# A change to a kernel

A Trainium2 kernel in raw Bass. Each change is traced through the code before it is run; then its result is given, and at the end why.

## The inputs

From the reference program:

~~~python
kernel_name = 'mk_xattn_ffn_d1_seqx_r4_3cdfb0'
~~~

The reference program's inputs, by name, type and shape:

~~~text
x: float32 [128, 128, 256]
ctx_1024: float32 [128, 128, 256]
L0_xattn_Wq: float32 [256, 256]
L0_xattn_bq: float32 [256]
L0_xattn_Wk: float32 [256, 256]
L0_xattn_bk: float32 [256]
L0_xattn_Wv: float32 [256, 256]
L0_xattn_bv: float32 [256]
L0_xattn_Wo: float32 [256, 256]
L0_xattn_bo: float32 [256]
L0_ffn_W1: float32 [256, 128]
L0_ffn_b1: float32 [128]
L0_ffn_W2: float32 [128, 8]
L0_ffn_b2: float32 [8]
L0_ffn_expert_W: float32 [8, 256, 256]
L0_ffn_expert_b: float32 [8, 256]
~~~

## The kernel

This version passes the check below. Parts that the changes do not touch are left out, as marked.

~~~python
import concourse.bass as bass
from concourse import mybir
from contextlib import ExitStack
F32 = mybir.dt.float32
F32R = mybir.dt.float32r
BF16 = mybir.dt.bfloat16
U32 = mybir.dt.uint32
I32 = mybir.dt.int32
ALU = mybir.AluOpType
ACT = mybir.ActivationFunctionType
def build(nc, x, ctx, wq, bq, wk, bk, wv, bv, wo, bo, w1, b1, w2, b2, we, be, out):
    TILES, P, D = x.shape
    KC = D // P
    E = we.shape[0]
    FF = w1.shape[1]
    C = 32
    NCH = P // C
    PAIRS = D // C
    HD = C // 2
    EPS = 1e-5
    TOKENS = TILES * P
    CAP = TOKENS + P
    SPARE = E * CAP
    ROW = D + 4
    MEAN, RSTD, TOKEN = D, D + 2, D + 3
    NOBODY = 1 << 20
    SLOTS = TILES + E
    STAGES = 5
    RING = 8
    WEIGHTS = 16 * (4 + E + 3 + 6)
    POOL_MADE = 18
    MADE = KC + 8
    FILL_STEPS = E + 4 + 3 * (E - 1) + 4
    with ExitStack() as stack:
        def sb(name, shape, dt=F32):
            return stack.enter_context(nc.sbuf_tensor(name, shape, dt))
        def bank(name):
            return stack.enter_context(nc.psum_tensor(name, [P, 512], F32))
        def sem(name):
            return stack.enter_context(nc.semaphore(name))
        buckets = nc.dram_tensor("buckets", (SPARE + P, ROW), F32, kind="Internal").ap()
        ident = sb("ident", [P, P])
        tri = sb("tri", [P, P])
        before = sb("before", [P, P], BF16)
        ones = sb("ones", [P, P], BF16)
        chunk_mask = sb("chunk_mask", [P, 2 * PAIRS, C])
# ... lines 47 to 56 left out
        bias_qkv = sb("bias_qkv", [P, 3 * D])
        bias_o = sb("bias_o", [P, D])
        bias_1 = sb("bias_1", [FF, 1])
# ... lines 60 to 72 left out
        w1_sb = sb("w1_sb", [P, KC, FF])
        w2_sb = sb("w2_sb", [FF, E])
        x_in = sb("x_in", [P, 2, D])
        ctx_in = sb("ctx_in", [P, 2, D])
        st1 = sb("st1", [P, 6])
        mv1 = sb("mv1", [P, 2])
        ve1 = sb("ve1", [P, 1])
        rstd1 = sb("rstd1", [P, 1])
        xn = sb("xn", [P, D])
        xc_hi = sb("xc_hi", [P, 2 * D], F32R)
        xc_lo = sb("xc_lo", [P, 2 * D], F32R)
        qk = sb("qk", [P, 2 * D])
        v = sb("v", [P, 2, D])
        qk_exp = sb("qk_exp", [P, 2 * D])
        qk_pos = sb("qk_pos", [P, 2 * D])
        qkp = sb("qkp", [P, 2 * D])
        qkT = sb("qkT", [P, 2, PAIRS, C])
        qsel = sb("qsel", [P, 2, PAIRS, 2, C])
        state = sb("state", [P, PAIRS, C])
        scores = sb("scores", [P, PAIRS, 2, C])
# ... lines 93 to 96 left out
        rz = sb("rz", [P, D])
        res0 = sb("res0", [P, PAIRS, C])
        resT = sb("resT", [P, PAIRS, C])
        res = sb("res", [P, D])
        att = sb("att", [P, D])
# ... lines 102 to 104 left out
        row = sb("row", [P, 2, ROW])
        st2 = sb("st2", [P, 6])
        ve2 = sb("ve2", [P, 1])
        x2n = sb("x2n", [P, D])
        x2_f = sb("x2_f", [P, D])
        hT = sb("hT", [FF, P])
# ... lines 111 to 137 left out
        b_xc = bank("b_xc")
        b_qk = bank("b_qk")
        b_v = bank("b_v")
        b_sc = bank("b_sc")
        b_st = bank("b_st")
        b_y = bank("b_y")
        b_z = bank("b_z")
# ... lines 145 to 155 left out
        s_mv1 = sem("s_mv1")
# ... lines 157 to 160 left out
        s_t1 = sem("s_t1")
        s_xch = sem("s_xch")
        s_xcl = sem("s_xcl")
        s_qk = sem("s_qk")
        s_v = sem("s_v")
        s_qkb = sem("s_qkb")
        s_vb = sem("s_vb")
        s_exp = sem("s_exp")
        s_qkp = sem("s_qkp")
        s_qkT = sem("s_qkT")
        s_qsel = sem("s_qsel")
        s_states = sem("s_states")
        s_sc = sem("s_sc")
        s_z = sem("s_z")
        s_state = sem("s_state")
        s_scores = sem("s_scores")
# ... lines 177 to 179 left out
        s_rz = sem("s_rz")
        s_o = sem("s_o")
        s_res0 = sem("s_res0")
        s_resT = sem("s_resT")
        s_res = sem("s_res")
        s_att = sem("s_att")
        s_attT = sem("s_attT")
# ... lines 187 to 189 left out
        s_x1s = sem("s_x1s")
        s_st2 = sem("s_st2")
        s_mv2 = sem("s_mv2")
        s_ve2 = sem("s_ve2")
        s_rstd2 = sem("s_rstd2")
        s_token = sem("s_token")
        s_x2n = sem("s_x2n")
# ... lines 197 to 199 left out
        s_hT = sem("s_hT")
        s_lgp = sem("s_lgp")
        s_pick = sem("s_pick")
        s_hot = sem("s_hot")
        s_ranked = sem("s_ranked")
        s_rank = sem("s_rank")
# ... lines 206 to 219 left out
        def n(t, per=1, k=0):
            i, d = t
            return 2 * per * i + per * d + k
        def half(t):
            i, d = t
            return i + d // 2
        def slot(t):
            return t[1] % 2
        def schedule(eng, step):
            def one(i, u, live):
                step(*((i, u - k) if live(k) else None for k in range(STAGES)))
            lead = STAGES + STAGES % 2
            for j in range(lead):
                one(j // 2, j % 2, lambda k: j - k >= 0)
            with eng.Fori(lead // 2, TILES // 2, 1) as i:
                for u in range(2):
                    one(i, u, lambda k: True)
            for j in range(TILES, TILES + STAGES - 1):
                one(j // 2, j % 2, lambda k: j - k < TILES)
        def tile_no(t):
            return 2 * t[0] + t[1] if isinstance(t[0], int) else TILES
        def of(dram, t):
            return dram.rearrange("(i u) p n -> i u p n", u=2)[bass.ds(half(t), 1), slot(t), :, :]\
                .rearrange("o p n -> (o p) n")
        def m(t, per=1, k=0):
            i, d = t
            return RING * per * i + per * d + k
        def turn(t):
            i, d = t
            return i + d // RING
        def slot_schedule(eng, step):
            for j in range(RING):
                step(*((0, j - k) if j - k >= 0 else None for k in range(3)))
            with eng.Fori(1, SLOTS // RING, 1) as i:
                for u in range(RING):
                    step(*((i, u - k) for k in range(3)))
            for j in range(SLOTS, SLOTS + 2):
                step(*((j // RING, j % RING - k) if j - k < SLOTS else None for k in range(3)))
        def slot_no_of(t):
            return RING * t[0] + t[1] if isinstance(t[0], int) else SLOTS
# ... lines 260 to 277 left out
            def step(norm, project, attend, merge, route):
                if norm:
                    if tile_no(norm) >= 2:
                        sp.wait_ge(s_xb, n(norm, k=-1))
                        sp.wait_ge(s_xn, n(norm, k=-1))
                    sp.dma_start(x_in[:, slot(norm), :], of(x, norm)).then_inc(s_x[slot(norm)], 16)
                    if tile_no(norm) >= 2:
                        sp.wait_ge(s_t1, n(norm, k=-1))
                    sp.dma_start(ctx_in[:, slot(norm), :], of(ctx, norm)).then_inc(s_ctx[slot(norm)], 16)
# ... lines 287 to 292 left out
            def slot_step(load, transpose, multiply):
                if load:
                    r = load[1] % RING
                    first_row = sp.value_load(row_of[0:1, bass.ds(m(load), 1)], min_val=0, max_val=SPARE)
                    if slot_no_of(load) >= RING:
                        sp.wait_ge(s_outs[r], 16 * turn(load))
                    sp.dma_start(rows2[:, r, :], buckets[bass.ds(first_row, P), :]).then_inc(s_rows2[r], 16)
            slot_schedule(sp, slot_step)
        @block.gpsimd
        def _(pool):
            pool.memset(ident[:, :], 0.0).then_inc(s_const, 1)
            pool.memset(tri[:, :], 1.0).then_inc(s_const, 1)
            pool.memset(before[:, :], 1.0).then_inc(s_const, 1)
# ... lines 306 to 311 left out
            pool.iota(iota8[:, :], pattern=[[1, E]], base=0, channel_multiplier=0,
                      allow_small_or_imprecise_dtypes=True).then_inc(s_const, 1)
            pool.iota(tokens[:, :], pattern=[[P, TILES]], base=0, channel_multiplier=1).then_inc(s_const, 1)
            pool.iota(pad_at[:, :], pattern=[[CAP, E]], base=0, channel_multiplier=1,
                      allow_small_or_imprecise_dtypes=True).then_inc(s_const, 1)
            pool.iota(multiples[:, :], pattern=[[P, TILES]], base=0, channel_multiplier=0,
                      allow_small_or_imprecise_dtypes=True).then_inc(s_const, 1)
            pool.iota(slot_no[:, :], pattern=[[1, SLOTS]], base=0, channel_multiplier=0,
                      allow_small_or_imprecise_dtypes=True).then_inc(s_const, 1)
            pool.wait_ge(s_const, 14)
            pool.affine_select(out=ident[:, :], in_=ident[:, :], compare_op=ALU.not_equal, fill=1.0,
# ... lines 323 to 329 left out
            def step(norm, project, attend, merge, route):
                if norm:
                    pool.wait_ge(s_mv1, n(norm, k=1))
                    pool.tensor_tensor(ve1[:, :], mv1[:, 1:2], eps_col[:, :], ALU.add).then_inc(s_ve1, 1)
                    pool.wait_ge(s_ve1, n(norm, k=1))
                    pool.tensor_tensor(rstd1[:, :], ve1[:, :], neg_half[:, :], ALU.pow).then_inc(s_rstd1, 1)
                if attend:
                    pool.wait_ge(s_zinv, n(attend, k=1))
                    pool.tensor_tensor(z_prod[:, :], z[:, :], z_inv[:, :], ALU.mult).then_inc(s_zprod, 1)
                if project:
                    if tile_no(project) >= 2:
                        pool.wait_ge(s_x1s, n(project, k=-1))
                    pool.wait_ge(s_x[slot(project)], 16 * half(project) + 16)
                    pool.tensor_tensor(xb[:, slot(project), :], x_in[:, slot(project), :], bias_o[:, :],
                                       ALU.add).then_inc(s_xb, 1)
                if merge:
                    pool.wait_ge(s_mv2, n(merge, k=1))
                    pool.tensor_tensor(ve2[:, :], row[:, slot(merge), MEAN + 1:MEAN + 2], eps_col[:, :],
                                       ALU.add).then_inc(s_ve2, 1)
                    pool.wait_ge(s_ve2, n(merge, k=1))
                    pool.tensor_tensor(row[:, slot(merge), RSTD:RSTD + 1], ve2[:, :], neg_half[:, :],
                                       ALU.pow).then_inc(s_rstd2, 1)
                    pool.tensor_copy(row[:, slot(merge), TOKEN:TOKEN + 1].bitcast(U32),
                                     tokens[:, bass.ds(n(merge), 1)]).then_inc(s_token, 1)
                if route:
                    pool.wait_ge(s_place, n(route, k=1))
                    pool.wait_ge(s_token, n(route, k=1))
                    pool.tensor_tensor(onehots[:, :], onehots[:, :], onehot[:, :], ALU.add).then_inc(s_hots, 1)
                    pool.indirect_dma_start(buckets, bass.IndirectOffsetOnAxis(place[:, slot(route):slot(route) + 1], 0),
                                            row[:, slot(route), :], None).then_inc(s_bucket[slot(route)], 16)
                if attend:
                    pool.wait_ge(s_res, n(attend, k=1))
                    pool.wait_ge(s_rz, n(attend, k=1))
                    pool.tensor_tensor(att[:, :], res[:, :], rz[:, :], ALU.mult).then_inc(s_att, 1)
            schedule(pool, step)
            pool.wait_ge(s_count, 3)
            for e in range(E):
                pool.indirect_dma_start(buckets, bass.IndirectOffsetOnAxis(pad_place[:, e:e + 1], 0),
                                        pad_row[:, :], None).then_inc(s_pad, 16)
            def slot_step(load, transpose, multiply):
# ... lines 370 to 372 left out
                if load:
                    r = load[1] % RING
                    pool.wait_ge(s_rows2[r], 16 * turn(load) + 16)
                    pool.tensor_tensor(token[:, r:r + 1], rows2[:, r, TOKEN:TOKEN + 1].bitcast(U32), zero_u[:, :],
                                       ALU.add).then_inc(s_tok2, 1)
                if multiply:
                    r = multiply[1] % RING
# ... lines 380 to 386 left out
        def _(act):
            act.preload_act_table_set("natural_log_exp_and_others")
            act.wait_ge(s_wld, WEIGHTS)
            act.activation(wqkv_hi[:, :, :], stage_small[:, :, 0:3 * D], ACT.Copy).then_inc(s_hi, 1)
            act.activation(wo_hi[:, :, :], stage_small[:, :, 3 * D:4 * D], ACT.Copy).then_inc(s_hi, 1)
            act.activation(be_hi[:, :, :], stage_be[:, :, :], ACT.Copy).then_inc(s_hi, 1)
            for k in range(KC):
                act.activation(we_hi[:, k, :, :], stage_w[:, k, :, :], ACT.Copy).then_inc(s_hi, 1)
            act.wait_ge(s_const, POOL_MADE)
            act.activation(ones_row[:, :], tri[0:1, :], ACT.Copy).then_inc(s_hi, 1)
            act.wait_ge(s_cst, MADE)
            def step(norm, project, attend, merge, route):
                if attend:
                    act.wait_ge(s_states, n(attend, k=1))
                    act.activation(state[C:2 * C, :, :], b_st[C:2 * C, 0:D].rearrange("p (a b) -> p a b", b=C),
                                   ACT.Copy).then_inc(s_state, 1)
                    act.activation(state[2 * C:P, :, :], b_st[2 * C:P, 0:D].rearrange("p (a b) -> p a b", b=C),
                                   ACT.Copy).then_inc(s_state, 1)
                    if tile_no(attend) >= 1:
                        act.wait_ge(s_rz, n(attend))
                    act.wait_ge(s_z, n(attend, k=1))
                    act.activation(z[:, :], b_z[:, 0:D], ACT.Copy).then_inc(s_zc, 1)
                    act.activation(z_ln[:, :], b_z[:, 0:D], ACT.Ln).then_inc(s_zc, 1)
                    act.wait_ge(s_zc, n(attend, 2, 2))
                    act.activation(z_inv[:, :], z_ln[:, :], ACT.Exp, scale=-1.0).then_inc(s_zinv, 1)
                if route:
                    act.wait_ge(s_x2T, n(route, k=1))
                    act.activation(x2_f[:, :], b_z[:, 0:D], ACT.Copy).then_inc(s_x2f, 1)
                if project:
                    act.wait_ge(s_qkb, n(project, k=1))
                    act.activation(qk_exp[:, :], qk[:, :], ACT.Exp).then_inc(s_exp, 1)
                if route:
                    act.wait_ge(s_hid, n(route, k=1))
                    act.activation(hT[:, :], b_st[0:FF, 0:P], ACT.Relu, bias=bias_1[:, :]).then_inc(s_hT, 1)
                if project:
                    act.activation(qk_pos[:, :], qk[:, :], ACT.Relu).then_inc(s_exp, 1)
                if merge:
                    act.wait_ge(s_attT, n(merge, k=1))
                    act.activation(attT_hi[:, :], b_sc[:, 0:D], ACT.Copy).then_inc(s_ath, 1)
                if norm:
                    act.wait_ge(s_t1, n(norm, k=1))
                    act.activation(xc_hi[:, :], b_xc[:, :], ACT.Copy).then_inc(s_xch, 1)
                if project:
                    act.wait_ge(s_qkT, n(project, k=1))
                    for h in range(2):
                        act.activation(qsel[:, slot(project), :, h, :], qkT[:, 0, :, :], ACT.Copy,
                                       scale=head_sel[:, h:h + 1]).then_inc(s_qsel, 1)
                if attend:
                    act.wait_ge(s_o, n(attend, k=1))
                    act.activation(res0[:, :, :],
                                   b_o[:, :].rearrange("p (a h b) -> p a h b", h=2, b=C)[:, :, 0, :],
                                   ACT.Copy, scale=head_sel[:, 0:1]).then_inc(s_res0, 1)
            schedule(act, step)
            def slot_step(load, transpose, multiply):
                if transpose:
                    act.wait_ge(s_x3T, m(transpose, k=1))
                    act.activation(x3_hi[:, transpose[1] % 2, :], (b_xc, b_sc)[transpose[1] % 2][:, 0:D],
                                   ACT.Copy).then_inc(s_x3h, 1)
            slot_schedule(act, slot_step)
        @block.vector
        def _(dve):
# ... lines 448 to 451 left out
            for c in range(NCH):
                dve.memset(head_sel[C * c:C * c + HD, 0:1], 1.0)
                last = dve.memset(head_sel[C * c:C * c + HD, 1:2], 0.0)
            last.then_inc(s_cst, 1)
            dve.wait_ge(s_const, POOL_MADE)
            for c in range(NCH):
                for h in range(2 * PAIRS):
                    last = dve.tensor_copy(chunk_mask[C * c:C * c + C, h, :], tri[C * c:C * c + C, C * c:C * c + C])
            last.then_inc(s_cst, 1)
            dve.wait_ge(s_hi, KC + 4)
            dve.tensor_tensor(wqkv_lo[:, :, :], stage_small[:, :, 0:3 * D], wqkv_hi[:, :, :].bitcast(F32),
                              ALU.subtract).then_inc(s_cst, 1)
            dve.tensor_tensor(wo_lo[:, :, :], stage_small[:, :, 3 * D:4 * D], wo_hi[:, :, :].bitcast(F32),
                              ALU.subtract).then_inc(s_cst, 1)
            dve.tensor_tensor(be_lo[:, :, :], stage_be[:, :, :], be_hi[:, :, :].bitcast(F32), ALU.subtract).then_inc(s_cst, 1)
            for k in range(KC):
                dve.tensor_tensor(we_lo[:, k, :, :], stage_w[:, k, :, :], we_hi[:, k, :, :].bitcast(F32),
                                  ALU.subtract).then_inc(s_cst, 1)
            dve.wait_ge(s_cst, MADE)
            def step(norm, project, attend, merge, route):
                if norm:
                    dve.wait_ge(s_x[slot(norm)], 16 * half(norm) + 16)
                    dve.bn_stats(st1[:, :], x_in[:, slot(norm), :]).then_inc(s_st1, 1)
                    dve.wait_ge(s_st1, n(norm, k=1))
                if project:
                    dve.wait_ge(s_qk, n(project, k=1))
                    dve.tensor_tensor(qk[:, :], b_qk[:, :], bias_qkv[:, 0:2 * D], ALU.add).then_inc(s_qkb, 1)
                if norm:
                    dve.bn_aggr(mv1[:, :], st1[:, :]).then_inc(s_mv1, 1)
                if attend:
                    dve.wait_ge(s_sc, n(attend, k=1))
                    dve.tensor_tensor(scores[:, :, :, :].rearrange("p a h b -> p (a h b)"), b_sc[:, :],
                                      chunk_mask[:, :, :].rearrange("p a b -> p (a b)"), ALU.mult).then_inc(s_scores, 1)
                if norm:
                    dve.wait_ge(s_rstd1, n(norm, k=1))
                    if tile_no(norm) >= 1:
                        dve.wait_ge(s_t1, n(norm))
                    dve.tensor_scalar(xn[:, :], x_in[:, slot(norm), :], mv1[:, 0:1], rstd1[:, 0:1],
                                      ALU.subtract, ALU.mult).then_inc(s_xn, 1)
                if route:
                    dve.wait_ge(s_lgp, n(route, k=1))
                    dve.tensor_tensor(logits[:, :], b_z[:, 0:E], bias_2[:, :], ALU.add).then_inc(s_pick, 1)
                if project:
                    dve.wait_ge(s_v, n(project, k=1))
                    dve.tensor_tensor(v[:, slot(project), :], b_v[:, 0:D], bias_qkv[:, 2 * D:3 * D],
                                      ALU.add).then_inc(s_vb, 1)
                if route:
                    dve.wait_ge(s_pick, n(route, 3, 1))
                if project:
                    dve.wait_ge(s_exp, n(project, 2, 2))
                    dve.scalar_tensor_tensor(qkp[:, :], qk_exp[:, :], 1.0, qk_pos[:, :], ALU.min, ALU.add).then_inc(s_qkp, 1)
                if route:
                    dve.max(top[:, :], logits[:, :]).then_inc(s_pick, 1)
                    dve.wait_ge(s_pick, n(route, 3, 2))
                if merge:
                    dve.wait_ge(s_ath, n(merge, k=1))
                    dve.tensor_tensor(attT_lo[:, :], b_sc[:, 0:D], attT_hi[:, :].bitcast(F32), ALU.subtract).then_inc(s_atl, 1)
                if route:
                    dve.max_index(pick[:, :], top[:, :], logits[:, :]).then_inc(s_pick, 1)
                if project:
                    dve.wait_ge(s_qkp, n(project, k=1))
                    dve.transpose(qkT[:, :, :, :].rearrange("p q a b -> p (q a b)"), qkp[:, :]).then_inc(s_qkT, 1)
                if route:
                    if tile_no(route) >= 1:
                        dve.wait_ge(s_hots, n(route))
                    dve.wait_ge(s_pick, n(route, 3, 3))
                    dve.tensor_scalar(onehot[:, :], iota8[:, :], pick[:, 0:1], None, ALU.is_equal).then_inc(s_hot, 1)
                if merge:
                    dve.wait_ge(s_y, n(merge, k=1))
                    dve.wait_ge(s_xb, n(merge, k=1))
                    if tile_no(merge) >= 2:
                        dve.wait_ge(s_bucket[slot(merge)], 16 * half(merge))
                    dve.tensor_tensor(row[:, slot(merge), 0:D], b_y[:, 0:D], xb[:, slot(merge), :], ALU.add).then_inc(s_x1s, 1)
                    dve.wait_ge(s_x1s, n(merge, k=1))
                    dve.bn_stats(st2[:, :], row[:, slot(merge), 0:D]).then_inc(s_st2, 1)
                    dve.wait_ge(s_st2, n(merge, k=1))
                if norm:
                    dve.wait_ge(s_xch, n(norm, k=1))
                    dve.tensor_tensor(xc_lo[:, :], b_xc[:, :], xc_hi[:, :].bitcast(F32), ALU.subtract).then_inc(s_xcl, 1)
                if merge:
                    dve.bn_aggr(row[:, slot(merge), MEAN:MEAN + 2], st2[:, :]).then_inc(s_mv2, 1)
                if attend:
                    dve.wait_ge(s_res0, n(attend, k=1))
                    dve.scalar_tensor_tensor(resT[:, :, :],
                                             b_o[:, :].rearrange("p (a h b) -> p a h b", h=2, b=C)[:, :, 1, :],
                                             head_sel[:, 1:2], res0[:, :, :], ALU.mult, ALU.add).then_inc(s_resT, 1)
                    dve.wait_ge(s_zprod, n(attend, k=1))
                    dve.scalar_tensor_tensor(rz[:, :], z_prod[:, :], 2.0, z_inv[:, :], ALU.subtract, ALU.mult,
                                             reverse0=True).then_inc(s_rz, 1)
                    dve.wait_ge(s_resT, n(attend, k=1))
                    dve.transpose(res[:, :], resT[:, :, :].rearrange("p a b -> p (a b)")).then_inc(s_res, 1)
                if route:
                    dve.wait_ge(s_ranked, n(route, k=1))
                    dve.scalar_tensor_tensor(ranked[:, :], b_v[:, D:D + E], 1.0, onehot[:, :], ALU.mult, ALU.mult,
                                             accum_out=rank[:, :]).then_inc(s_rank, 1)
                    dve.wait_ge(s_rank, n(route, k=1))
                    dve.tensor_scalar(place[:, slot(route):slot(route) + 1], pick[:, 0:1], float(CAP), rank[:, 0:1],
                                      ALU.mult, ALU.add).then_inc(s_place, 1)
                if merge:
                    dve.wait_ge(s_rstd2, n(merge, k=1))
                    dve.tensor_scalar(x2n[:, :], row[:, slot(merge), 0:D], row[:, slot(merge), MEAN:MEAN + 1],
                                      row[:, slot(merge), RSTD:RSTD + 1], ALU.subtract, ALU.mult).then_inc(s_x2n, 1)
            schedule(dve, step)
            done = [0]
            def chain(ins):
                done[0] += 1
                ins.then_inc(s_fill, 1)
                dve.wait_ge(s_fill, done[0])
            dve.wait_ge(s_count, 1)
            dve.tensor_copy(count[:, :], b_v[:, 0:E]).then_inc(s_count, 1)
            dve.wait_ge(s_count, 2)
            dve.tensor_tensor(pad_place[:, :], count[:, :], pad_at[:, :], ALU.add).then_inc(s_count, 1)
            for e in range(E):
                chain(dve.tensor_scalar(over[:, :], multiples[:, :], count[0:1, e:e + 1], None, ALU.is_lt, ALU.add,
# ... lines 566 to 582 left out
            def slot_step(load, transpose, multiply):
                if transpose:
                    dve.wait_ge(s_x3h, m(transpose, k=1))
                    dve.tensor_tensor(x3_lo[:, transpose[1] % 2, :], (b_xc, b_sc)[transpose[1] % 2][:, 0:D],
                                      x3_hi[:, transpose[1] % 2, :].bitcast(F32), ALU.subtract).then_inc(s_x3l, 1)
                if load:
                    r = load[1] % RING
# ... lines 590 to 592 left out
                    dve.tensor_scalar(x3n[:, load[1] % 2, :], rows2[:, r, 0:D], rows2[:, r, MEAN:MEAN + 1],
                                      rows2[:, r, RSTD:RSTD + 1], ALU.subtract, ALU.mult).then_inc(s_x3n, 1)
                if multiply:
                    r = multiply[1] % RING
# ... lines 597 to 599 left out
                    dve.tensor_tensor(sums[:, r, :], (b_qk, b_v)[multiply[1] % 2][:, 0:D], rows2[:, r, 0:D],
                                      ALU.add).then_inc(s_sums, 1)
            slot_schedule(dve, slot_step)
        @block.tensor
        def _(pe):
            pe.wait_ge(s_const, POOL_MADE)
            pe.wait_ge(s_cst, MADE)
            pe.wait_ge(s_wld, WEIGHTS)
            def split_product(dst, lhs_hi, lhs_lo, rhs_hi, rhs_lo, last_of_group=True):
                parts = [(k, a, b) for k in range(KC) for a, b in
                         ((lhs_hi, rhs_hi), (lhs_hi, rhs_lo), (lhs_lo, rhs_hi))]
                for i, (k, a, b) in enumerate(parts):
                    last = pe.matmul(dst, a(k), b(k), start=(i == 0), stop=(last_of_group and i == len(parts) - 1))
                return last
            def rows(c):
                return slice(C * c, C * c + C)
            def step(norm, project, attend, merge, route):
                a = slot(attend) if attend else 0
                def score(pairs):
                    for p in pairs:
                        for c in range(NCH):
                            last = pe.matmul(b_sc[rows(c), 2 * C * p:2 * C * (p + 1)], qkT[rows(c), 1, p, :],
                                             qsel[rows(c), a, p, :, :], start=True, stop=True)
                    return last
                def attention(pairs):
                    for p in pairs:
                        for c in range(NCH):
                            last = pe.matmul(b_o[rows(c), 2 * C * p:2 * C * (p + 1)], v[rows(c), a, C * p:C * p + C],
                                             scores[rows(c), p, :, :], start=True, stop=(c == 0))
                        for c in range(1, NCH):
                            last = pe.matmul(b_o[rows(c), 2 * C * p:2 * C * (p + 1)], state[rows(c), p, :],
                                             qsel[rows(c), a, p, :, :], start=False, stop=True)
                    return last
                def project_to(dst, of_ctx, first):
                    at = D * of_ctx
                    return split_product(dst, lambda k: xc_hi[:, at + k * P:at + (k + 1) * P],
                                         lambda k: xc_lo[:, at + k * P:at + (k + 1) * P],
                                         lambda k: wqkv_hi[:, k, first:first + D], lambda k: wqkv_lo[:, k, first:first + D])
                if attend:
                    pe.wait_ge(s_qkp, n(attend, k=1))
                    pe.wait_ge(s_vb, n(attend, k=1))
                    for p in range(PAIRS):
                        for c in range(NCH - 1, 0, -1):
                            last = pe.matmul(b_st[rows(c), C * p:C * p + C], qkp[0:C * c, D + C * p:D + C * p + C],
                                             v[0:C * c, a, C * p:C * p + C], start=True, stop=True)
                    last.then_inc(s_states, 1)
                    if tile_no(attend) >= 3:
                        pe.wait_ge(s_pick, n(attend, 3, -8))
                    pe.wait_ge(s_qkT, n(attend, k=1))
                    pe.wait_ge(s_qsel, n(attend, 2, 2))
                    pe.matmul(b_z[:, 0:D], tri[:, :], qkp[:, 0:D], start=True, stop=True).then_inc(s_z, 1)
                    score(range(0, 2))
                if project:
                    pe.wait_ge(s_xcl, n(project, k=1))
                    if tile_no(project) >= 1:
                        pe.wait_ge(s_qkb, n(project))
                    project_to(b_qk[:, 0:D], 0, 0)
                if attend:
                    score(range(2, 4))
                if route:
                    pe.wait_ge(s_x2n, n(route, k=1))
                    if attend:
                        pe.wait_ge(s_zc, n(attend, 2, 2))
                    for k in range(KC):
                        last = pe.transpose(b_z[:, k * P:(k + 1) * P], x2n[:, k * P:(k + 1) * P], ident[:, :])
                    last.then_inc(s_x2T, 1)
                if project:
                    project_to(b_qk[:, D:2 * D], 1, D).then_inc(s_qk, 1)
                if attend:
                    score(range(4, PAIRS)).then_inc(s_sc, 1)
                if route:
                    pe.wait_ge(s_x2f, n(route, k=1))
                    if attend:
                        pe.wait_ge(s_state, n(attend, 2, 2))
                    for k in range(KC):
                        last = pe.matmul(b_st[0:FF, 0:P], w1_sb[:, k, :], x2_f[:, k * P:(k + 1) * P],
                                         start=(k == 0), stop=(k == KC - 1))
                    last.then_inc(s_hid, 1)
                if project:
                    if tile_no(project) >= 4:
                        pe.wait_ge(s_rank, n(project, k=-3))
                    project_to(b_v[:, 0:D], 1, 2 * D).then_inc(s_v, 1)
                if route:
                    pe.wait_ge(s_hT, n(route, k=1))
                    pe.matmul(b_z[:, 0:E], hT[:, :], w2_sb[:, :], start=True, stop=True).then_inc(s_lgp, 1)
                if attend:
                    pe.wait_ge(s_state, n(attend, 2, 2))
                    if tile_no(attend) >= 1:
                        pe.wait_ge(s_resT, n(attend))
                    pe.wait_ge(s_scores, n(attend, k=1))
                if merge:
                    pe.wait_ge(s_att, n(merge, k=1))
                    for k in range(KC):
                        last = pe.transpose(b_sc[:, k * P:(k + 1) * P], att[:, k * P:(k + 1) * P], ident[:, :])
                    last.then_inc(s_attT, 1)
                if attend:
                    attention(range(0, 2))
                if norm:
                    pe.wait_ge(s_xn, n(norm, k=1))
                    pe.wait_ge(s_ctx[slot(norm)], 16 * half(norm) + 16)
                    for k in range(KC):
                        pe.transpose(b_xc[:, k * P:(k + 1) * P], xn[:, k * P:(k + 1) * P], ident[:, :])
                    for k in range(KC):
                        last = pe.transpose(b_xc[:, D + k * P:D + (k + 1) * P],
                                            ctx_in[:, slot(norm), k * P:(k + 1) * P], ident[:, :])
                    last.then_inc(s_t1, 1)
                if attend:
                    attention(range(2, 4))
                if merge:
                    pe.wait_ge(s_atl, n(merge, k=1))
                    if tile_no(merge) >= 1:
                        pe.wait_ge(s_x1s, n(merge))
                    split_product(b_y[:, 0:D],
                                  lambda k: attT_hi[:, k * P:(k + 1) * P], lambda k: attT_lo[:, k * P:(k + 1) * P],
                                  lambda k: wo_hi[:, k, :], lambda k: wo_lo[:, k, :]).then_inc(s_y, 1)
                if attend:
                    attention(range(4, PAIRS)).then_inc(s_o, 1)
                if route:
                    pe.wait_ge(s_hot, n(route, k=1))
                    if project:
                        pe.wait_ge(s_vb, n(project, k=1))
                    if tile_no(route) >= 1:
                        pe.wait_ge(s_hots, n(route))
                    pe.matmul(b_v[:, D:D + E], before[:, :], onehot[:, :], start=True, stop=False)
                    pe.matmul(b_v[:, D:D + E], ones[:, :], onehots[:, :], start=False, stop=True).then_inc(s_ranked, 1)
            schedule(pe, step)
            pe.wait_ge(s_hots, TILES)
            pe.wait_ge(s_rank, TILES)
            pe.matmul(b_v[:, 0:E], ones[:, :], onehots[:, :], start=True, stop=True).then_inc(s_count, 1)
            pe.wait_ge(s_fill, FILL_STEPS)
            def slot_step(load, transpose, multiply):
                if transpose:
# ... lines 732 to 735 left out
                    for k in range(KC):
                        last = pe.transpose((b_xc, b_sc)[h][:, k * P:(k + 1) * P], x3n[:, h, k * P:(k + 1) * P], ident[:, :])
                    last.then_inc(s_x3T, 1)
                if multiply:
                    h = multiply[1] % 2
# ... lines 741 to 753 left out
_INS = ["x", "ctx_1024", "L0_xattn_Wq", "L0_xattn_bq", "L0_xattn_Wk", "L0_xattn_bk", "L0_xattn_Wv",
        "L0_xattn_bv", "L0_xattn_Wo", "L0_xattn_bo", "L0_ffn_W1", "L0_ffn_b1", "L0_ffn_W2", "L0_ffn_b2",
        "L0_ffn_expert_W", "L0_ffn_expert_b"]
def kernel(**inputs):
# ... lines 758 to 762 left out
    for name in _INS:
        a = np.ascontiguousarray(inputs[name])
        arrays[f"in_{name}"] = a
        args.append(nc.dram_tensor(f"in_{name}", a.shape, mybir.dt.from_np(a.dtype), kind="ExternalInput").ap())
    out = nc.dram_tensor("out", arrays["in_x"].shape, F32, kind="ExternalOutput").ap()
# ... lines 768 to 770 left out
~~~

## The check

Each version is built for the chip and then run in the instruction-level simulator with its race detector on. The run must end, and the outputs must be finite and agree with the reference within bounds. A version can fail by a data race, a semaphore race, a deadlock, NaN or inf, wrong values, a read of memory that it has not written, or a refusal by the build. The simulator fills memory that was never written with NaN and refuses most reads of bytes that still belong to an earlier tile.

## Change 1, to the kernel above

~~~diff
--- before.py
+++ after.py
@@ -79,8 +79,8 @@
         ve1 = sb("ve1", [P, 1])
         rstd1 = sb("rstd1", [P, 1])
         xn = sb("xn", [P, D])
-        xc_hi = sb("xc_hi", [P, 2 * D], F32R)
-        xc_lo = sb("xc_lo", [P, 2 * D], F32R)
+        xc_hi = sb("xc_hi", [P, 2, 2 * D], F32R)
+        xc_lo = sb("xc_lo", [P, 2, 2 * D], F32R)
         qk = sb("qk", [P, 2 * D])
         v = sb("v", [P, 2, D])
         qk_exp = sb("qk_exp", [P, 2 * D])
@@ -333,6 +333,10 @@
                     pool.tensor_tensor(ve1[:, :], mv1[:, 1:2], eps_col[:, :], ALU.add).then_inc(s_ve1, 1)
                     pool.wait_ge(s_ve1, n(norm, k=1))
                     pool.tensor_tensor(rstd1[:, :], ve1[:, :], neg_half[:, :], ALU.pow).then_inc(s_rstd1, 1)
+                if merge:
+                    pool.wait_ge(s_res, n(merge, k=1))
+                    pool.wait_ge(s_rz, n(merge, k=1))
+                    pool.tensor_tensor(att[:, :], res[:, :], rz[:, :], ALU.mult).then_inc(s_att, 1)
                 if attend:
                     pool.wait_ge(s_zinv, n(attend, k=1))
                     pool.tensor_tensor(z_prod[:, :], z[:, :], z_inv[:, :], ALU.mult).then_inc(s_zprod, 1)
@@ -357,10 +361,6 @@
                     pool.tensor_tensor(onehots[:, :], onehots[:, :], onehot[:, :], ALU.add).then_inc(s_hots, 1)
                     pool.indirect_dma_start(buckets, bass.IndirectOffsetOnAxis(place[:, slot(route):slot(route) + 1], 0),
                                             row[:, slot(route), :], None).then_inc(s_bucket[slot(route)], 16)
-                if attend:
-                    pool.wait_ge(s_res, n(attend, k=1))
-                    pool.wait_ge(s_rz, n(attend, k=1))
-                    pool.tensor_tensor(att[:, :], res[:, :], rz[:, :], ALU.mult).then_inc(s_att, 1)
             schedule(pool, step)
             pool.wait_ge(s_count, 3)
             for e in range(E):
@@ -397,11 +397,6 @@
             act.wait_ge(s_cst, MADE)
             def step(norm, project, attend, merge, route):
                 if attend:
-                    act.wait_ge(s_states, n(attend, k=1))
-                    act.activation(state[C:2 * C, :, :], b_st[C:2 * C, 0:D].rearrange("p (a b) -> p a b", b=C),
-                                   ACT.Copy).then_inc(s_state, 1)
-                    act.activation(state[2 * C:P, :, :], b_st[2 * C:P, 0:D].rearrange("p (a b) -> p a b", b=C),
-                                   ACT.Copy).then_inc(s_state, 1)
                     if tile_no(attend) >= 1:
                         act.wait_ge(s_rz, n(attend))
                     act.wait_ge(s_z, n(attend, k=1))
@@ -409,23 +404,28 @@
                     act.activation(z_ln[:, :], b_z[:, 0:D], ACT.Ln).then_inc(s_zc, 1)
                     act.wait_ge(s_zc, n(attend, 2, 2))
                     act.activation(z_inv[:, :], z_ln[:, :], ACT.Exp, scale=-1.0).then_inc(s_zinv, 1)
+                if attend:
+                    act.wait_ge(s_states, n(attend, k=1))
+                    act.activation(state[C:2 * C, :, :], b_st[C:2 * C, 0:D].rearrange("p (a b) -> p a b", b=C),
+                                   ACT.Copy).then_inc(s_state, 1)
+                    act.activation(state[2 * C:P, :, :], b_st[2 * C:P, 0:D].rearrange("p (a b) -> p a b", b=C),
+                                   ACT.Copy).then_inc(s_state, 1)
                 if route:
                     act.wait_ge(s_x2T, n(route, k=1))
                     act.activation(x2_f[:, :], b_z[:, 0:D], ACT.Copy).then_inc(s_x2f, 1)
                 if project:
                     act.wait_ge(s_qkb, n(project, k=1))
                     act.activation(qk_exp[:, :], qk[:, :], ACT.Exp).then_inc(s_exp, 1)
+                    act.activation(qk_pos[:, :], qk[:, :], ACT.Relu).then_inc(s_exp, 1)
                 if route:
                     act.wait_ge(s_hid, n(route, k=1))
-                    act.activation(hT[:, :], b_st[0:FF, 0:P], ACT.Relu, bias=bias_1[:, :]).then_inc(s_hT, 1)
-                if project:
-                    act.activation(qk_pos[:, :], qk[:, :], ACT.Relu).then_inc(s_exp, 1)
+                    act.activation(hT[:, :], b_y[0:FF, 0:P], ACT.Relu, bias=bias_1[:, :]).then_inc(s_hT, 1)
+                if norm:
+                    act.wait_ge(s_t1, n(norm, k=1))
+                    act.activation(xc_hi[:, slot(norm), :], b_xc[:, :], ACT.Copy).then_inc(s_xch, 1)
                 if merge:
                     act.wait_ge(s_attT, n(merge, k=1))
                     act.activation(attT_hi[:, :], b_sc[:, 0:D], ACT.Copy).then_inc(s_ath, 1)
-                if norm:
-                    act.wait_ge(s_t1, n(norm, k=1))
-                    act.activation(xc_hi[:, :], b_xc[:, :], ACT.Copy).then_inc(s_xch, 1)
                 if project:
                     act.wait_ge(s_qkT, n(project, k=1))
                     for h in range(2):
@@ -473,33 +473,35 @@
                     dve.wait_ge(s_x[slot(norm)], 16 * half(norm) + 16)
                     dve.bn_stats(st1[:, :], x_in[:, slot(norm), :]).then_inc(s_st1, 1)
                     dve.wait_ge(s_st1, n(norm, k=1))
+                if route:
+                    dve.wait_ge(s_rstd2, n(route, k=1))
+                    dve.tensor_scalar(x2n[:, :], row[:, slot(route), 0:D], row[:, slot(route), MEAN:MEAN + 1],
+                                      row[:, slot(route), RSTD:RSTD + 1], ALU.subtract, ALU.mult).then_inc(s_x2n, 1)
+                if norm:
+                    dve.bn_aggr(mv1[:, :], st1[:, :]).then_inc(s_mv1, 1)
                 if project:
                     dve.wait_ge(s_qk, n(project, k=1))
                     dve.tensor_tensor(qk[:, :], b_qk[:, :], bias_qkv[:, 0:2 * D], ALU.add).then_inc(s_qkb, 1)
-                if norm:
-                    dve.bn_aggr(mv1[:, :], st1[:, :]).then_inc(s_mv1, 1)
-                if attend:
-                    dve.wait_ge(s_sc, n(attend, k=1))
-                    dve.tensor_tensor(scores[:, :, :, :].rearrange("p a h b -> p (a h b)"), b_sc[:, :],
-                                      chunk_mask[:, :, :].rearrange("p a b -> p (a b)"), ALU.mult).then_inc(s_scores, 1)
                 if norm:
                     dve.wait_ge(s_rstd1, n(norm, k=1))
                     if tile_no(norm) >= 1:
                         dve.wait_ge(s_t1, n(norm))
                     dve.tensor_scalar(xn[:, :], x_in[:, slot(norm), :], mv1[:, 0:1], rstd1[:, 0:1],
                                       ALU.subtract, ALU.mult).then_inc(s_xn, 1)
+                if attend:
+                    dve.wait_ge(s_sc, n(attend, k=1))
+                    dve.tensor_tensor(scores[:, :, :, :].rearrange("p a h b -> p (a h b)"), b_sc[:, :],
+                                      chunk_mask[:, :, :].rearrange("p a b -> p (a b)"), ALU.mult).then_inc(s_scores, 1)
+                if project:
+                    dve.wait_ge(s_exp, n(project, 2, 2))
+                    dve.scalar_tensor_tensor(qkp[:, :], qk_exp[:, :], 1.0, qk_pos[:, :], ALU.min, ALU.add).then_inc(s_qkp, 1)
                 if route:
                     dve.wait_ge(s_lgp, n(route, k=1))
                     dve.tensor_tensor(logits[:, :], b_z[:, 0:E], bias_2[:, :], ALU.add).then_inc(s_pick, 1)
-                if project:
-                    dve.wait_ge(s_v, n(project, k=1))
-                    dve.tensor_tensor(v[:, slot(project), :], b_v[:, 0:D], bias_qkv[:, 2 * D:3 * D],
-                                      ALU.add).then_inc(s_vb, 1)
-                if route:
                     dve.wait_ge(s_pick, n(route, 3, 1))
                 if project:
-                    dve.wait_ge(s_exp, n(project, 2, 2))
-                    dve.scalar_tensor_tensor(qkp[:, :], qk_exp[:, :], 1.0, qk_pos[:, :], ALU.min, ALU.add).then_inc(s_qkp, 1)
+                    dve.wait_ge(s_qkp, n(project, k=1))
+                    dve.transpose(qkT[:, :, :, :].rearrange("p q a b -> p (q a b)"), qkp[:, :]).then_inc(s_qkT, 1)
                 if route:
                     dve.max(top[:, :], logits[:, :]).then_inc(s_pick, 1)
                     dve.wait_ge(s_pick, n(route, 3, 2))
@@ -508,14 +510,18 @@
                     dve.tensor_tensor(attT_lo[:, :], b_sc[:, 0:D], attT_hi[:, :].bitcast(F32), ALU.subtract).then_inc(s_atl, 1)
                 if route:
                     dve.max_index(pick[:, :], top[:, :], logits[:, :]).then_inc(s_pick, 1)
-                if project:
-                    dve.wait_ge(s_qkp, n(project, k=1))
-                    dve.transpose(qkT[:, :, :, :].rearrange("p q a b -> p (q a b)"), qkp[:, :]).then_inc(s_qkT, 1)
+                if norm:
+                    dve.wait_ge(s_xch, n(norm, k=1))
+                    dve.tensor_tensor(xc_lo[:, slot(norm), :], b_xc[:, :], xc_hi[:, slot(norm), :].bitcast(F32), ALU.subtract).then_inc(s_xcl, 1)
                 if route:
                     if tile_no(route) >= 1:
                         dve.wait_ge(s_hots, n(route))
                     dve.wait_ge(s_pick, n(route, 3, 3))
                     dve.tensor_scalar(onehot[:, :], iota8[:, :], pick[:, 0:1], None, ALU.is_equal).then_inc(s_hot, 1)
+                if project:
+                    dve.wait_ge(s_v, n(project, k=1))
+                    dve.tensor_tensor(v[:, slot(project), :], b_v[:, 0:D], bias_qkv[:, 2 * D:3 * D],
+                                      ALU.add).then_inc(s_vb, 1)
                 if merge:
                     dve.wait_ge(s_y, n(merge, k=1))
                     dve.wait_ge(s_xb, n(merge, k=1))
@@ -525,16 +531,14 @@
                     dve.wait_ge(s_x1s, n(merge, k=1))
                     dve.bn_stats(st2[:, :], row[:, slot(merge), 0:D]).then_inc(s_st2, 1)
                     dve.wait_ge(s_st2, n(merge, k=1))
-                if norm:
-                    dve.wait_ge(s_xch, n(norm, k=1))
-                    dve.tensor_tensor(xc_lo[:, :], b_xc[:, :], xc_hi[:, :].bitcast(F32), ALU.subtract).then_inc(s_xcl, 1)
-                if merge:
-                    dve.bn_aggr(row[:, slot(merge), MEAN:MEAN + 2], st2[:, :]).then_inc(s_mv2, 1)
                 if attend:
                     dve.wait_ge(s_res0, n(attend, k=1))
                     dve.scalar_tensor_tensor(resT[:, :, :],
                                              b_o[:, :].rearrange("p (a h b) -> p a h b", h=2, b=C)[:, :, 1, :],
                                              head_sel[:, 1:2], res0[:, :, :], ALU.mult, ALU.add).then_inc(s_resT, 1)
+                if merge:
+                    dve.bn_aggr(row[:, slot(merge), MEAN:MEAN + 2], st2[:, :]).then_inc(s_mv2, 1)
+                if attend:
                     dve.wait_ge(s_zprod, n(attend, k=1))
                     dve.scalar_tensor_tensor(rz[:, :], z_prod[:, :], 2.0, z_inv[:, :], ALU.subtract, ALU.mult,
                                              reverse0=True).then_inc(s_rz, 1)
@@ -547,10 +551,6 @@
                     dve.wait_ge(s_rank, n(route, k=1))
                     dve.tensor_scalar(place[:, slot(route):slot(route) + 1], pick[:, 0:1], float(CAP), rank[:, 0:1],
                                       ALU.mult, ALU.add).then_inc(s_place, 1)
-                if merge:
-                    dve.wait_ge(s_rstd2, n(merge, k=1))
-                    dve.tensor_scalar(x2n[:, :], row[:, slot(merge), 0:D], row[:, slot(merge), MEAN:MEAN + 1],
-                                      row[:, slot(merge), RSTD:RSTD + 1], ALU.subtract, ALU.mult).then_inc(s_x2n, 1)
             schedule(dve, step)
             done = [0]
             def chain(ins):
@@ -632,30 +632,31 @@
                     return last
                 def project_to(dst, of_ctx, first):
                     at = D * of_ctx
-                    return split_product(dst, lambda k: xc_hi[:, at + k * P:at + (k + 1) * P],
-                                         lambda k: xc_lo[:, at + k * P:at + (k + 1) * P],
+                    return split_product(dst, lambda k: xc_hi[:, slot(project), at + k * P:at + (k + 1) * P],
+                                         lambda k: xc_lo[:, slot(project), at + k * P:at + (k + 1) * P],
                                          lambda k: wqkv_hi[:, k, first:first + D], lambda k: wqkv_lo[:, k, first:first + D])
                 if attend:
                     pe.wait_ge(s_qkp, n(attend, k=1))
+                    pe.wait_ge(s_qkT, n(attend, k=1))
+                    pe.wait_ge(s_qsel, n(attend, 2, 2))
+                    if tile_no(attend) >= 3:
+                        pe.wait_ge(s_pick, n(attend, 3, -8))
+                    pe.matmul(b_z[:, 0:D], tri[:, :], qkp[:, 0:D], start=True, stop=True).then_inc(s_z, 1)
+                    score(range(0, 2))
+                if project:
+                    pe.wait_ge(s_xcl, n(project, k=1))
+                    if tile_no(project) >= 1:
+                        pe.wait_ge(s_qkb, n(project))
+                    project_to(b_qk[:, 0:D], 0, 0)
+                if attend:
                     pe.wait_ge(s_vb, n(attend, k=1))
                     for p in range(PAIRS):
                         for c in range(NCH - 1, 0, -1):
                             last = pe.matmul(b_st[rows(c), C * p:C * p + C], qkp[0:C * c, D + C * p:D + C * p + C],
                                              v[0:C * c, a, C * p:C * p + C], start=True, stop=True)
                     last.then_inc(s_states, 1)
-                    if tile_no(attend) >= 3:
-                        pe.wait_ge(s_pick, n(attend, 3, -8))
-                    pe.wait_ge(s_qkT, n(attend, k=1))
-                    pe.wait_ge(s_qsel, n(attend, 2, 2))
-                    pe.matmul(b_z[:, 0:D], tri[:, :], qkp[:, 0:D], start=True, stop=True).then_inc(s_z, 1)
-                    score(range(0, 2))
-                if project:
-                    pe.wait_ge(s_xcl, n(project, k=1))
-                    if tile_no(project) >= 1:
-                        pe.wait_ge(s_qkb, n(project))
-                    project_to(b_qk[:, 0:D], 0, 0)
-                if attend:
-                    score(range(2, 4))
+                if project:
+                    project_to(b_qk[:, D:2 * D], 1, D).then_inc(s_qk, 1)
                 if route:
                     pe.wait_ge(s_x2n, n(route, k=1))
                     if attend:
@@ -663,37 +664,14 @@
                     for k in range(KC):
                         last = pe.transpose(b_z[:, k * P:(k + 1) * P], x2n[:, k * P:(k + 1) * P], ident[:, :])
                     last.then_inc(s_x2T, 1)
-                if project:
-                    project_to(b_qk[:, D:2 * D], 1, D).then_inc(s_qk, 1)
-                if attend:
-                    score(range(4, PAIRS)).then_inc(s_sc, 1)
+                if attend:
+                    score(range(2, PAIRS)).then_inc(s_sc, 1)
                 if route:
                     pe.wait_ge(s_x2f, n(route, k=1))
-                    if attend:
-                        pe.wait_ge(s_state, n(attend, 2, 2))
                     for k in range(KC):
-                        last = pe.matmul(b_st[0:FF, 0:P], w1_sb[:, k, :], x2_f[:, k * P:(k + 1) * P],
+                        last = pe.matmul(b_y[0:FF, 0:P], w1_sb[:, k, :], x2_f[:, k * P:(k + 1) * P],
                                          start=(k == 0), stop=(k == KC - 1))
                     last.then_inc(s_hid, 1)
-                if project:
-                    if tile_no(project) >= 4:
-                        pe.wait_ge(s_rank, n(project, k=-3))
-                    project_to(b_v[:, 0:D], 1, 2 * D).then_inc(s_v, 1)
-                if route:
-                    pe.wait_ge(s_hT, n(route, k=1))
-                    pe.matmul(b_z[:, 0:E], hT[:, :], w2_sb[:, :], start=True, stop=True).then_inc(s_lgp, 1)
-                if attend:
-                    pe.wait_ge(s_state, n(attend, 2, 2))
-                    if tile_no(attend) >= 1:
-                        pe.wait_ge(s_resT, n(attend))
-                    pe.wait_ge(s_scores, n(attend, k=1))
-                if merge:
-                    pe.wait_ge(s_att, n(merge, k=1))
-                    for k in range(KC):
-                        last = pe.transpose(b_sc[:, k * P:(k + 1) * P], att[:, k * P:(k + 1) * P], ident[:, :])
-                    last.then_inc(s_attT, 1)
-                if attend:
-                    attention(range(0, 2))
                 if norm:
                     pe.wait_ge(s_xn, n(norm, k=1))
                     pe.wait_ge(s_ctx[slot(norm)], 16 * half(norm) + 16)
@@ -703,17 +681,37 @@
                         last = pe.transpose(b_xc[:, D + k * P:D + (k + 1) * P],
                                             ctx_in[:, slot(norm), k * P:(k + 1) * P], ident[:, :])
                     last.then_inc(s_t1, 1)
+                if route:
+                    pe.wait_ge(s_hT, n(route, k=1))
+                if attend:
+                    pe.wait_ge(s_state, n(attend, 2, 2))
+                    if tile_no(attend) >= 1:
+                        pe.wait_ge(s_resT, n(attend))
+                    pe.wait_ge(s_scores, n(attend, k=1))
+                if route:
+                    pe.matmul(b_z[:, 0:E], hT[:, :], w2_sb[:, :], start=True, stop=True).then_inc(s_lgp, 1)
+                if attend:
+                    attention(range(0, 2))
+                if merge:
+                    pe.wait_ge(s_att, n(merge, k=1))
+                    for k in range(KC):
+                        last = pe.transpose(b_sc[:, k * P:(k + 1) * P], att[:, k * P:(k + 1) * P], ident[:, :])
+                    last.then_inc(s_attT, 1)
                 if attend:
                     attention(range(2, 4))
+                if project:
+                    if tile_no(project) >= 4:
+                        pe.wait_ge(s_rank, n(project, k=-3))
+                    project_to(b_v[:, 0:D], 1, 2 * D).then_inc(s_v, 1)
+                if attend:
+                    attention(range(4, 6))
                 if merge:
                     pe.wait_ge(s_atl, n(merge, k=1))
-                    if tile_no(merge) >= 1:
-                        pe.wait_ge(s_x1s, n(merge))
                     split_product(b_y[:, 0:D],
                                   lambda k: attT_hi[:, k * P:(k + 1) * P], lambda k: attT_lo[:, k * P:(k + 1) * P],
                                   lambda k: wo_hi[:, k, :], lambda k: wo_lo[:, k, :]).then_inc(s_y, 1)
                 if attend:
-                    attention(range(4, PAIRS)).then_inc(s_o, 1)
+                    attention(range(6, PAIRS)).then_inc(s_o, 1)
                 if route:
                     pe.wait_ge(s_hot, n(route, k=1))
                     if project:
~~~

### Trace

1. Hunks in order.
- `xc_hi`, `xc_lo` become `[P, 2, 2 * D]`.
- Pool: the `att` product moves from `attend`, at the end of the step, to `merge`, near its start.
- ACT: the `state` copies go behind the z chain, `qk_pos` goes before `hT`, `hT` reads `b_y`, and `xc_hi[:, slot(norm), :]` goes before `attT_hi`.
- DVE: `x2n` moves from `merge` to the start of `route`. `xn`, `scores`, `qkp`, `qkT`, `xc_lo`, `v` and the `bn_aggr` into `row` are reordered.
- PE: `project_to` indexes the slot. The z matmul precedes the states; scores split as 0-1 and 2 onward; hidden goes to `b_y`; norm transposes move ahead of the v projection; attention splits 0-1, 2-3, 4-5, rest. Waits removed: `s_state` before hidden, `s_x1s` before `b_y`.

In step j the tiles are norm j, project j-1, attend j-2, merge j-3, route j-4.

2. Shapes and space. `b_xc` has 512 columns and `xc_hi[:, slot(norm), :]` has 2D = 512, since D transposes plus D fill the bank. `slot` returns a Python 0 or 1, also for negative d. Growth is 2 x 2048 bytes per partition, which is small; the total cannot be formed.

3. Does ACT overwrite `xc_hi` while PE still reads it? PE now issues t1(j) before `project_to(b_v...)` of j-1. For j=5, ACT writes slot 1 after `s_t1` 6, while the v projection reads tile 4 in slot 0. Slot 1's last reader was tile 3's v projection in step 4, ahead of t1(5) on PE. The Trainium skill's tensor-engine page states that matmuls complete in program order, so `s_t1` covers it. `xc_lo` follows through `s_xch`.

4. `b_xc` itself: t1(5) overwrites tile 4's transposes, which ACT and DVE read. Earlier in the same step PE executes `pe.wait_ge(s_xcl, n(project, k=1))` = 5, whose DVE increment follows `s_xch` 5. In step 0 there is no earlier use.

5. `b_y` now has two users. Hidden(j-4) is written while DVE may still read y(j-4)? PE has passed `pe.wait_ge(s_x2n, n(route, k=1))`; `x2n` waits `s_rstd2`, which follows `s_mv2`, which follows `s_x1s` of the same tile. Then y(j-3) overwrites hidden(j-4): `pe.wait_ge(s_hT, n(route, k=1))` stands before it, so ACT has read. The removed `s_x1s` wait asked for tiles through j-4; whenever merge is at least tile 1, route is present and the `s_x2n` chain gives it. Merge tile 0 has no predecessor. Both groups are unbroken in the bank, so their start flags do not harm each other.

6. `b_st` loses its hidden user. States(j-2) needs the copies of j-3 to be over: PE waited `s_state`, `n(attend, 2, 2)`, in step j-1. ACT's write of `state` follows `s_states`, behind the attention matmuls of j-3 on PE.

7. `b_z`. z(j-2) waits `s_pick` 3(j-2)-8+... that is `n(attend, 3, -8)` = 3(j-5)+1, the logits of tile j-5. ACT's reads of z(j-3) finished before its later `state` copies, through its own `s_zc` wait, and PE waited on `s_state`. The x2n transposes wait `s_zc`; the lgp matmul follows `s_x2f`. In the tail without attend, step TILES+3 say, the transposes wait `s_x2n`, which DVE issues after the earlier logits read and its `s_pick` wait. That keeps the bank ordered.

8. Does the earlier `qkp` overwrite tile j-2's copy while PE uses it? DVE waits `s_exp`; ACT got there through `s_qkb`, and DVE through `s_qk`, which comes from the k projection. PE issues that after both the z matmul and all states matmuls. Those are PE's readers of `qkp`, so the write is late enough for them.

9. The earlier `qkT` transpose: scores 2 to PAIRS run after the k projection, so `s_qk` would not suffice. DVE, however, runs `dve.wait_ge(s_sc, n(attend, k=1))` for `scores` ahead of the transpose, and `s_sc` comes from the last score. ACT's reads for `qsel` of j-2 were waited by PE before any score. `qk_exp`, `qk_pos` and `qk` are rewritten only after DVE's `s_qkp` and `s_exp` waits of the prior tile.

10. `att`, `res`, `rz`. Pool's att(j-3) now reads `res` in step j, and DVE writes res(j-2) in that same step. Before it DVE waits `s_ath` for merge, which follows `s_attT`, which follows `s_att`. So both `rz` and `res` writes come after the read. `att` over PE's read of att(j-4): Pool waits `s_res` of j-3, which follows `s_o` of step j-1, issued after those transposes. `z_prod` is rewritten after Pool waits `s_rz`.

11. `x2n` and `row`. In step j DVE reads row slot (j-4)%2; the later merge write goes to (j-3)%2. The next write to that slot is in step j+1, after this read on DVE and after the `s_bucket` wait. `x2n` overwrites tile j-5's copy after DVE waited `s_lgp` of j-5, behind its transposes. `hT` and `x2_f` are covered by the same chain.

12. `b_v` and `v`. v(j-1) into `b_v` needs `v` of j-2 read: PE waited `s_vb` for attend before the states. `s_rank` at `n(project, k=-3)` = j-4 covers tiles through j-5. `v` slot (j-1)%2 was last read by attention(j-3), earlier on PE than `s_v`.

13. `b_sc` and `b_o`. Scores(j-2) follow PE's `s_atl` of the prior step. The att transposes follow `s_scores`, whose wait precedes them; the tail had waited already. Attention waits `s_resT`, which follows `s_res0`; each pair's accumulation is finished before foreign matmuls intervene.

14. Deadlock walk for a middle step. PE: z, scores 0-1, q, states, k give `s_qk`. DVE: bn_stats, x2n (rstd2 from the prior step), mv1, qk. Pool gives rstd1 and att (res from the prior step). DVE gives xn. ACT: z chain, state, x2f, exp, pos; PE hidden, then t1; ACT hT, xc_hi. DVE scores after `s_sc`, then qkp. PE passes hT, state, scores; lgp, attention, attT. DVE logits, qkT, top, atl, xc_lo, hot. PE v, then y; DVE v, x1s. ACT attT_hi, qsel, res0 after `s_o`; DVE resT, mv2, rz, res, then ranked and place. Pool's zprod precedes its `s_x1s` wait in `project`, and what that x1s needs of Pool, the rstd1 and att among it, is already issued. No cycle. Pool's route waits on place and token last.

15. Ends. Step 0 runs norm only; step 1 waits xcl 1; step 2 starts attend with vb 1 from step 1. The last merge runs in step TILES+2 and route in TILES+3, with att and x2n inside those. The slot phase uses `b_xc`, `b_sc`, `b_qk`, `b_v` after `s_fill`; its omitted lines stay unchanged by the diff.

16. Weighing. No fault was reached. The riskiest new access is the early `qkT` write, closed by the `s_sc` wait; next is the shared `b_y`, closed by `s_x2n` and `s_hT`. The forecast is that the version passes.

Verdict before the run: it passes the check (chance of passing: 88 in 100).

### Result

The version passed the check.

## Why change 1 passed

A near version failed with a data race:

~~~text
RaceCondition: Single-core race (core 0)
WRITE(xc_hi) without proper synchronization with prior op READ(xc_hi) which is PE instruction #22, but this WRITE is only synchronized with PE instructions through #20.
Prior Instruction I-1921 :  PE Matmult out=[dt.float32@b_v_set:[[512, 128], [1, 256]]] in=[dt.float32r@wqkv_lo_set+512:[[1536, 128], [1, 256]], dt.float32r@xc_hi_set+256:[[512, 128], [1, 128]]] start_tensor_calc=False stop_tensor_calc=False tile_size=(128, 128) tile_position=(0, 0) 
[cut]
~~~

From that version to this one:

~~~diff
--- before.py
+++ after.py
@@ -80,6 +80,6 @@
         rstd1 = sb("rstd1", [P, 1])
         xn = sb("xn", [P, D])
-        xc_hi = sb("xc_hi", [P, 2 * D], F32R)
-        xc_lo = sb("xc_lo", [P, 2 * D], F32R)
+        xc_hi = sb("xc_hi", [P, 2, 2 * D], F32R)
+        xc_lo = sb("xc_lo", [P, 2, 2 * D], F32R)
         qk = sb("qk", [P, 2 * D])
         v = sb("v", [P, 2, D])
@@ -423,5 +423,5 @@
                 if norm:
                     act.wait_ge(s_t1, n(norm, k=1))
-                    act.activation(xc_hi[:, :], b_xc[:, :], ACT.Copy).then_inc(s_xch, 1)
+                    act.activation(xc_hi[:, slot(norm), :], b_xc[:, :], ACT.Copy).then_inc(s_xch, 1)
                 if merge:
                     act.wait_ge(s_attT, n(merge, k=1))
@@ -513,5 +513,5 @@
                 if norm:
                     dve.wait_ge(s_xch, n(norm, k=1))
-                    dve.tensor_tensor(xc_lo[:, :], b_xc[:, :], xc_hi[:, :].bitcast(F32), ALU.subtract).then_inc(s_xcl, 1)
+                    dve.tensor_tensor(xc_lo[:, slot(norm), :], b_xc[:, :], xc_hi[:, slot(norm), :].bitcast(F32), ALU.subtract).then_inc(s_xcl, 1)
                 if route:
                     if tile_no(route) >= 1:
@@ -633,6 +633,6 @@
                 def project_to(dst, of_ctx, first):
                     at = D * of_ctx
-                    return split_product(dst, lambda k: xc_hi[:, at + k * P:at + (k + 1) * P],
-                                         lambda k: xc_lo[:, at + k * P:at + (k + 1) * P],
+                    return split_product(dst, lambda k: xc_hi[:, slot(project), at + k * P:at + (k + 1) * P],
+                                         lambda k: xc_lo[:, slot(project), at + k * P:at + (k + 1) * P],
                                          lambda k: wqkv_hi[:, k, first:first + D], lambda k: wqkv_lo[:, k, first:first + D])
                 if attend:
~~~

The place most easily broken is `xc_hi`. PE now issues the norm transposes, with `last.then_inc(s_t1, 1)`, before `project_to(b_v[:, 0:D], 1, 2 * D)` of the previous tile. ACT writes `xc_hi` after only `act.wait_ge(s_t1, n(norm, k=1))`, so that v projection may still be reading.

The near version had one buffer. Its message names exactly this pair: a PE `Matmult` into `b_v_set` reading `xc_hi_set+256` (the ctx half, with `wqkv_lo_set+512`), against a WRITE of `xc_hi` synchronized only through an earlier PE instruction.

Here the write goes to `xc_hi[:, slot(norm), :]` and the read to `xc_hi[:, slot(project), ...]`. Norm and project are consecutive tiles, so the slots differ. The write's own slot was last read by the v projection of two tiles earlier, issued on PE before this `s_t1`; the tensor-engine page has matmuls complete in program order. `xc_lo` follows through `s_xch`.

In the original kernel one buffer sufficed because the v projection stood ahead of the transposes that raise `s_t1`.

The deciding rule, that a write must be ordered after the earlier read, comes from the message; the order itself comes from the code.

The trace in hindsight. The forecast was right. Step 3 decided it: it found the pair that the near version raced on and closed it by slot and PE order.

Step 14 holds in its listing: "DVE logits, qkT, top, atl, xc_lo, hot" follows "qkp" correctly, and the route block does end Pool's step, so "Pool's route waits on place and token last" holds too.

Step 7's "3(j-2)-8+... that is" is unfinished; its result 3(j-5)+1 recounts correctly. 

Step 15 relies on the diff leaving the omitted slot lines unchanged. The result settles the simulator's view of the shared `b_y` and the earlier `qkT`; the chip was not run.

To carry over. When a producer's semaphore increment is moved ahead of an older reader on the same engine, check whether the buffer overwritten after that increment is the one the older reader still uses, or another slot whose last reader precedes the increment.
